# First version of a hand-synchronised macaron block: two dequantised FFN halves around a software-pipelined 16-head attention with hi/lo split operands

A Trainium2 kernel in raw Bass, reviewed for correctness before it was run.

## The reference

~~~python
import numpy as np
import jax
import jax.numpy as jnp
def _softmax(x, axis=-1):
    return jax.nn.softmax(x, axis=axis)
def _gelu(x):
    return jax.nn.gelu(x, approximate=True)
def _silu(x):
    return jax.nn.silu(x)
def _sigmoid(x):
    return jax.nn.sigmoid(x)
def _layernorm(x, axis=-1, eps=1e-05):
    m = jnp.mean(x, axis=axis, keepdims=True)
    v = jnp.var(x, axis=axis, keepdims=True)
    return (x - m) / jnp.sqrt(v + eps)
def _scatter_add(tgt, idx, src, axis=0):
    return tgt.at[idx].add(src)
def _segment_sum(src, seg, n):
    return jax.ops.segment_sum(src, seg, n)
kernel_name = 'mk_macaron_d1_jaxref_r8_3cca5e'
def setup_inputs(seed: int=0):
    np.random.seed(seed)
    _w = jnp.asarray
    def _L0_attn_setup():
        import jax, jax.numpy as jnp
        import numpy as np
        N_HEAD = 16
        D_K = 64
        D_V = 64
        EMBED = 128
        BATCH = 4
        SEQ = 256
        key = jax.random.key(seed)
        ks = jax.random.split(key, 12)
        s = lambda d: 1.0 / np.sqrt(d)
        u = lambda k, shape, d: jax.random.uniform(k, shape, jnp.float32, -s(d), s(d))
        return {'z': jax.random.normal(ks[0], (BATCH, SEQ, EMBED), jnp.float32), 'wq': u(ks[1], (EMBED, D_K), D_K), 'wk': u(ks[2], (EMBED, D_K), D_K), 'wv': u(ks[3], (EMBED, D_V), D_V), 'fcq_w': u(ks[4], (D_K, N_HEAD * D_K), D_K), 'fcq_b': u(ks[5], (N_HEAD * D_K,), N_HEAD * D_K), 'fck_w': u(ks[6], (D_K, N_HEAD * D_K), D_K), 'fck_b': u(ks[7], (N_HEAD * D_K,), N_HEAD * D_K), 'fcv_w': u(ks[8], (D_V, N_HEAD * D_V), D_V), 'fcv_b': u(ks[9], (N_HEAD * D_V,), N_HEAD * D_V), 'fco_w': u(ks[10], (N_HEAD * D_V, EMBED), EMBED), 'fco_b': u(ks[11], (EMBED,), EMBED)}
    _L0_attn_in = _L0_attn_setup()
    def _L0_ffn_setup():
        import jax, jax.numpy as jnp
        import numpy as np
        DIM = 128
        HIDDEN = 384
        SCALE = 1.0 / 127.0
        def _dequant(w_int, dtype):
            return w_int.astype(dtype) * jnp.asarray(SCALE, dtype)
        key = jax.random.key(seed)
        k_x, k_g, k_u, k_d = jax.random.split(key, 4)
        x = jax.random.normal(k_x, (4, 256, DIM), dtype=jnp.float32)
        w_gate = jax.random.randint(k_g, (HIDDEN, DIM), -127, 128, dtype=jnp.int32)
        w_up = jax.random.randint(k_u, (HIDDEN, DIM), -127, 128, dtype=jnp.int32)
        w_down = jax.random.randint(k_d, (DIM, HIDDEN), -127, 128, dtype=jnp.int32)
        return {'x': x, 'w_gate': w_gate, 'w_up': w_up, 'w_down': w_down}
    _L0_ffn_in = _L0_ffn_setup()
    _d = {'L0_attn_z': _L0_attn_in['z'], 'L0_attn_wq': _L0_attn_in['wq'], 'L0_attn_wk': _L0_attn_in['wk'], 'L0_attn_wv': _L0_attn_in['wv'], 'L0_attn_fcq_w': _L0_attn_in['fcq_w'], 'L0_attn_fcq_b': _L0_attn_in['fcq_b'], 'L0_attn_fck_w': _L0_attn_in['fck_w'], 'L0_attn_fck_b': _L0_attn_in['fck_b'], 'L0_attn_fcv_w': _L0_attn_in['fcv_w'], 'L0_attn_fcv_b': _L0_attn_in['fcv_b'], 'L0_attn_fco_w': _L0_attn_in['fco_w'], 'L0_attn_fco_b': _L0_attn_in['fco_b'], 'L0_ffn_w_gate': _L0_ffn_in['w_gate'], 'L0_ffn_w_up': _L0_ffn_in['w_up'], 'L0_ffn_w_down': _L0_ffn_in['w_down']}
    _x0 = _d['L0_attn_z']
    _d['L0_attn_z'] = jax.random.normal(jax.random.fold_in(jax.random.key(seed), 1), (1, 2048, 128), dtype=_x0.dtype)
    del _x0
    return _d
def reference(L0_attn_z, L0_attn_wq, L0_attn_wk, L0_attn_wv, L0_attn_fcq_w, L0_attn_fcq_b, L0_attn_fck_w, L0_attn_fck_b, L0_attn_fcv_w, L0_attn_fcv_b, L0_attn_fco_w, L0_attn_fco_b, L0_ffn_w_gate, L0_ffn_w_up, L0_ffn_w_down):
    def _L0_attn_ref(z, wq, wk, wv, fcq_w, fcq_b, fck_w, fck_b, fcv_w, fcv_b, fco_w, fco_b):
        import jax, jax.numpy as jnp
        import numpy as np
        N_HEAD = 16
        D_K = 64
        D_V = 64
        EMBED = 128
        BATCH = 4
        SEQ = 256
        b, n, _ = z.shape
        scale = jnp.sqrt(jnp.float32(D_K))
        q = z @ wq @ fcq_w + fcq_b
        k = z @ wk @ fck_w + fck_b
        v = z @ wv @ fcv_w + fcv_b
        q = q.reshape(b, n, N_HEAD, D_K)
        k = k.reshape(b, n, N_HEAD, D_K)
        v = v.reshape(b, n, N_HEAD, D_V)
        scores = jnp.einsum('bihd,bjhd->bhij', q, k) / scale
        attn = jax.nn.softmax(scores, axis=-1)
        out = jnp.einsum('bhij,bjhd->bihd', attn, v)
        out = out.reshape(b, n, N_HEAD * D_V)
        return out @ fco_w + fco_b
    def _L0_ffn_ref(x, w_gate, w_up, w_down):
        import jax, jax.numpy as jnp
        import numpy as np
        DIM = 128
        HIDDEN = 384
        SCALE = 1.0 / 127.0
        def _dequant(w_int, dtype):
            return w_int.astype(dtype) * jnp.asarray(SCALE, dtype)
        wg = _dequant(w_gate, x.dtype)
        wu = _dequant(w_up, x.dtype)
        wd = _dequant(w_down, x.dtype)
        gate = jnp.einsum('bsd,hd->bsh', x, wg)
        up = jnp.einsum('bsd,hd->bsh', x, wu)
        h = jax.nn.silu(gate) * up
        return jnp.einsum('bsh,dh->bsd', h, wd)
    x = L0_attn_z
    x = x + 0.5 * _L0_ffn_ref(_layernorm(x, axis=-1), L0_ffn_w_gate, L0_ffn_w_up, L0_ffn_w_down)
    x = x + _L0_attn_ref(_layernorm(x, axis=-1), L0_attn_wq, L0_attn_wk, L0_attn_wv, L0_attn_fcq_w, L0_attn_fcq_b, L0_attn_fck_w, L0_attn_fck_b, L0_attn_fcv_w, L0_attn_fcv_b, L0_attn_fco_w, L0_attn_fco_b)
    x = x + 0.5 * _L0_ffn_ref(_layernorm(x, axis=-1), L0_ffn_w_gate, L0_ffn_w_up, L0_ffn_w_down)
    return x
_drawn_inputs = setup_inputs
def setup_inputs(seed=0):
    import zlib
    import numpy as np
    out = dict(_drawn_inputs(seed))
    spreads = {}
    factors = {'L0_attn_wq': 8.0,
     'L0_attn_wk': 8.0,
     'L0_attn_wv': 8.0,
     'L0_attn_fcq_w': 8.0,
     'L0_attn_fcq_b': 8.0,
     'L0_attn_fck_w': 8.0,
     'L0_attn_fck_b': 200.0,
     'L0_attn_fcv_w': 8.0,
     'L0_attn_fcv_b': 64.0,
     'L0_attn_fco_w': 8.0,
     'L0_attn_fco_b': 200.0}
    for name, (base, spread) in spreads.items():
        noise = np.random.default_rng([zlib.crc32(name.encode()), seed]).standard_normal(out[name].shape)
        drawn = base * np.exp(spread * noise) if base else spread * noise
        out[name] = jnp.asarray(drawn.astype(out[name].dtype))
    for name, factor in factors.items():
        out[name] = (out[name] * factor).astype(out[name].dtype)
    return out
~~~

## The kernel

A first version; none has passed the check yet.

The kernel runs the whole block in raw Bass on five engine streams: layer norm, SwiGLU FFN, 16-head attention over 2048 tokens, then the second FFN. Q and K are held as float32r hi/lo pairs so that the scores keep near-fp32 accuracy. The negated row maxima enter the score matmul through two extra contraction rows. Attention is a rolled loop of 512 steps with a short prologue and epilogue, in which the next head's projections, the maxima two blocks ahead and the output product run as side jobs. Each V projection is folded with its slice of the output projection into one matrix per head.

~~~python
from contextlib import ExitStack
import concourse.bass as bass
from concourse import mybir
F32 = mybir.dt.float32
F32R = mybir.dt.float32r
F16 = mybir.dt.float16
I32 = mybir.dt.int32
ALU = mybir.AluOpType
ACT = mybir.ActivationFunctionType
AXX = mybir.AxisListType.X
P = 128
SEQ, EMBED, HIDDEN = 2048, 128, 384
HEADS, DK = 16, 64
EPS = 1e-5
SCALE = 1.0 / 127.0
T_RANGE = 4096.0
TILES = SEQ // P
QB = 512
NQB = SEQ // QB
TPB = QB // P
KPS = 2
SPB = TILES // KPS
HC = HIDDEN // P
G_ALL = HEADS * NQB
STEPS = G_ALL * SPB
AHEAD = 2
LAG = 3
PAIR = 2 * NQB * SPB
FIRST = 6
ROUNDS = HEADS // 2 - 1
RING = 4
FFN_ORDER = [("T", 0), ("T", 1), ("H", 0), ("T", 2), ("H", 1), ("D", 0), ("T", 3), ("H", 2), ("D", 1),
             ("H", 3), ("D", 2), ("D", 3)]
def side_jobs(t):
    g, j = divmod(t, SPB)
    h, b = divmod(g, NQB)
    jobs = []
    if j == 1 and g + 1 < G_ALL:
        jobs.append(("maxima", g + 1, 0))
    if j % 2 == 0 and h + 1 < HEADS and b < 2:
        jobs.append(("k" if b == 0 else "q", h + 1, j // 2))
    if j == 3 and g >= 1:
        jobs.append(("sums", g - 1, 0))
    if j == 5 and g >= 1:
        jobs.append(("out", g - 1, 0))
    return jobs
def has_scores(t):
    return t < STEPS
def has_product(t):
    return LAG <= t < STEPS + LAG
def has_maxima(t):
    return t < STEPS - AHEAD * SPB
SIDE_PER_PAIR = sum(len(side_jobs(PAIR + t)) for t in range(PAIR))
CHAIN_PER_PAIR = 2 * (NQB + NQB) + 2 * (2 * NQB)
class Turn:
    def __init__(self, local, turn, absolute):
        self.local = local
        self.turn = turn
        self.absolute = absolute
    def value(self, n, per_pair):
        return n if self.turn is None else self.turn * per_pair + n
    def t(self, offset=0):
        return self.value(self.local + offset, PAIR)
def run_steps(engine, step):
    for n in range(FIRST):
        step(Turn(n, None, n))
    with engine.Fori(0, ROUNDS) as turn:
        for n in range(FIRST, FIRST + PAIR):
            step(Turn(n, turn, n + PAIR))
    for n in range(ROUNDS * PAIR + FIRST, STEPS + SPB):
        step(Turn(n, None, n))
class Count:
    def __init__(self, per_pair):
        self.n = 0
        self.per_pair = per_pair
        self.entered = None
    def add(self, at):
        if at.turn is not None and self.entered is None:
            self.entered = self.n
        if at.turn is None and self.entered is not None:
            assert self.n == self.entered + self.per_pair, (self.n, self.entered, self.per_pair)
            self.n = self.entered + ROUNDS * self.per_pair
            self.entered = None
        self.n += 1
    def value(self, at, n=None):
        return at.value(self.n if n is None else n, self.per_pair)
def build(nc, z, wq, wk, wv, fcq_w, fcq_b, fck_w, fck_b, fcv_w, fcv_b, fco_w, fco_b, w_gate, w_up, w_down,
          out):
    ctx = ExitStack()
    with ctx:
        def sb(name, shape, dt=F32):
            return ctx.enter_context(nc.sbuf_tensor(name, shape, dt))
        def sem(name):
            return ctx.enter_context(nc.semaphore(name))
        X = sb("X", [P, TILES, EMBED])
        XN = sb("XN", [P, TILES, EMBED])
        XT = sb("XT", [P, SEQ])
        OUT = XN
        stats = sb("stats", [P, TILES, 6])
        meanvar = sb("meanvar", [P, TILES, 2])
        std = sb("std", [P, TILES])
        rstd = sb("rstd", [P, TILES])
        ident = sb("ident", [P, P])
        ones = sb("ones", [P, P])
        ones16 = sb("ones16", [P, 32], F16)
        quarter = sb("quarter", [P, 2])
        epsc = sb("epsc", [P, 1])
        w_int = sb("w_int", [P, 3, HIDDEN], I32)
        w_deq = sb("w_deq", [P, 3, HIDDEN])
        w_t = sb("w_t", [P, 3, HIDDEN])
        work = sb("work", [P, 2 * HC * QB])
        hT = work[:, :].rearrange("p (r c q) -> p r c q", r=2, c=HC)
        Pf = work[:, 0:2 * KPS * QB].rearrange("p (r n) -> p r n", r=2)
        sg = sb("sg", [P, 2, QB])
        w_in = sb("w_in", [P, 3, 2, DK])
        fqk = sb("fqk", [P, 2 * HEADS * DK])
        fq, fk = (fqk[:, i * HEADS * DK:(i + 1) * HEADS * DK].rearrange("p (h d) -> p h d", h=HEADS)
                  for i in range(2))
        Pl = fqk[:, :].bitcast(F16).rearrange("p (r n) -> p r n", r=RING)
        fv = sb("fv", [DK, HEADS * DK])
        fvT = sb("fvT", [P, HEADS // 2, 2, DK])
        fo_u = sb("fo_u", [P, HEADS // 2 * EMBED])
        fo = fo_u[:, :].rearrange("p (c e) -> p c e", e=EMBED)
        U, sums = fo_u[:, 0:QB], fo_u[:, QB:2 * QB]
        b_rows = sb("b_rows", [HEADS, 4, DK])
        bv_rows = sb("bv_rows", [HEADS // 2, P])
        bo_row = sb("bo_row", [1, EMBED])
        bqk = sb("bqk", [P, HEADS, 2])
        bh = sb("bh", [P, 2])
        bv = sb("bv", [P, HEADS // 2])
        W4 = sb("W4", [P, HEADS, 4, DK], F32R)
        Wh = sb("Wh", [P, 4, 2, DK], F32R)
        TQ = sb("TQ", [P, SEQ], F32R)
        TK = sb("TK", [P, SEQ], F32R)
        TV = sb("TV", [P, SEQ])
        TT = sb("TT", [P, TILES, 2, DK], F16)
        amax = sb("amax", [P, 1])
        asafe = sb("asafe", [P, 1])
        arec = sb("arec", [P, 1])
        ascale = sb("ascale", [P, 1])
        aback = sb("aback", [P, 1])
        GG = sb("GG", [P, HEADS * EMBED])
        bout = sb("bout", [P, EMBED])
        KK = [sb(f"KK{i}", [P, SEQ], F32R) for i in range(2)]
        K1 = [sb(f"K1{i}", [P, SEQ], F32R) for i in range(2)]
        QQ = [sb(f"QQ{i}", [P, SEQ], F32R) for i in range(2)]
        QL = [sb(f"QL{i}", [P, SEQ], F32R) for i in range(2)]
        pm = sb("pm", [P, 2, TPB, TILES // TPB])
        nmax = sb("nmax", [P, TPB])
        nm_parts = sb("nm_parts", [P, 2, TPB])
        nm_rows = sb("nm_rows", [2 * TPB, P])
        Ph = sb("Ph", [P, RING, KPS * QB], F16)
        rsum = sb("rsum", [P, TPB])
        banks = ctx.enter_context(nc.psum_tensor("banks", [P, 8, QB], F32))
        S = [banks[:, 0:2, :], banks[:, 2:4, :]]
        MB, SIDE, UB, SUMB = (banks[:, i, :] for i in range(4, 8))
        gate_banks = [banks[:, 0, :], banks[:, 1, :]]
        up_banks = [banks[:, 2, :], banks[:, 3, :]]
        gen_banks = [banks[:, i, :] for i in range(4, 8)]
        x_in = [sem(f"x_in{i}") for i in range(NQB)]
        wffn_in, watt_in, wfc_in = sem("wffn_in"), sem("watt_in"), sem("wfc_in")
        zeroed, const_ready = sem("zeroed"), sem("const_ready")
        dve_chain = sem("dve_chain")
        deq_ready = sem("deq_ready")
        stats_ready, std_ready, xn_ready = sem("stats_ready"), sem("std_ready"), sem("xn_ready")
        gen_full, gen_free = sem("gen_full"), sem("gen_free")
        gate_full, silu_ready = sem("gate_full"), sem("silu_ready")
        up_full, h_ready = sem("up_full"), sem("h_ready")
        tv_ready, bout_ready, x_biased = sem("tv_ready"), sem("bout_ready"), sem("x_biased")
        first_max_full, first_max_free = sem("first_max_full"), sem("first_max_free")
        scores_ready, exp_done, lo_ready, product_done = (
            sem("scores_ready"), sem("exp_done"), sem("lo_ready"), sem("product_done"))
        max_full, max_free = sem("max_full"), sem("max_free")
        side_full, side_free = sem("side_full"), sem("side_free")
        u_free = sem("u_free")
        nm_ready, nm_rows_ready, nm_written = sem("nm_ready"), sem("nm_rows_ready"), sem("nm_written")
        dve_loop = sem("dve_loop")
        weights_ready = sem("weights_ready")
        out_ready, stored = sem("out_ready"), sem("stored")
        W_FILLS = 5
        FFN_FILLS = 2 * NQB
        block = ctx.enter_context(nc.Block())
        def write_maxima_rows(sp, g, count):
            sp.wait_ge(nm_rows_ready, count)
            ql = QL[g // NQB % 2]
            b = g % NQB
            sp.dma_start(ql[DK:DK + 2, QB * b:QB * (b + 1)].bitcast(F32), nm_rows[:, :]).then_inc(nm_written, 16)
        def n_of(at, g):
            return g if at.turn is None else g - 2 * NQB
        def head_of(at, h):
            return h if at.turn is None else at.turn * 2 + (h - 2)
        def evacuate_k(h, b, full, link_):
            own = slice(QB * b, QB * (b + 1))
            kk, k1 = KK[h % 2], K1[h % 2]
            nc.vector.tensor_scalar(k1[0:DK, own], full[0:DK, :], bh[0:DK, 1:2], None, ALU.add)
            link_(nc.vector.tensor_scalar(kk[:, own], full, bh[:, 1:2], None, ALU.add))
            return nc.vector.scalar_tensor_tensor(kk[DK:P, own], full[DK:P, :], bh[DK:P, 1:2],
                                                  kk[DK:P, own].bitcast(F32), ALU.add, ALU.subtract)
        def evacuate_q(h, b, full, link_):
            own = slice(QB * b, QB * (b + 1))
            qq, ql = QQ[h % 2], QL[h % 2]
            link_(nc.vector.tensor_scalar(qq[:, own], full, bh[:, 0:1], None, ALU.add))
            return nc.vector.scalar_tensor_tensor(ql[0:DK, own], full[0:DK, :], bh[0:DK, 0:1],
                                                  qq[0:DK, own].bitcast(F32), ALU.add, ALU.subtract)
        def negate_maxima(g, link_):
            link_(nc.vector.tensor_reduce(nmax[:, :], pm[:, g % 2, :, :], AXX, ALU.max, negate=True))
            link_(nc.vector.tensor_copy(nm_parts[:, 0, :].bitcast(F32R), nmax[:, :]))
            return nc.vector.tensor_tensor(nm_parts[:, 1, :].bitcast(F32R), nmax[:, :], nm_parts[:, 0, :],
                                           ALU.subtract)
        @block.sync
        def _(sp):
            z_view = z.rearrange("o (b t p) d -> b p (o t) d", p=P, t=TPB)
            for b in range(NQB):
                sp.dma_start(X[:, TPB * b:TPB * (b + 1), :], z_view[b]).then_inc(x_in[b], 16)
            for i, w in enumerate((wq, wk, wv)):
                for twice in range(2):
                    sp.dma_start(w_in[:, i, twice, :], w).then_inc(watt_in, 16)
            for g in range(1):
                write_maxima_rows(sp, g, g + 1)
            with sp.Fori(0, ROUNDS) as turn:
                for g in range(1, 1 + 2 * NQB):
                    write_maxima_rows(sp, g, turn * (2 * NQB) + (g + 1))
            for g in range(1 + ROUNDS * 2 * NQB, G_ALL):
                write_maxima_rows(sp, g, g + 1)
            out_view = out.rearrange("o (b t p) d -> b p (o t) d", p=P, t=TPB)
            for b in range(NQB):
                sp.wait_ge(out_ready, b + 1)
                sp.dma_start(out_view[b], OUT[:, TPB * b:TPB * (b + 1), :]).then_inc(stored, 16)
            sp.wait_ge(stored, 16 * NQB)
        @block.gpsimd
        def _(pool):
            nc.gpsimd.memset(ident[:, :], 0.0).then_inc(zeroed, 1)
            pool.wait_ge(zeroed, 1)
            nc.gpsimd.affine_select(out=ident[:, :], in_=ident[:, :], compare_op=ALU.not_equal, fill=1.0,
                                    base=0, pattern=[[-1, P]], channel_multiplier=1).then_inc(const_ready, 1)
            nc.gpsimd.memset(ones[:, :], 1.0)
            nc.gpsimd.memset(ones16[:, :], 1.0)
            nc.gpsimd.memset(quarter[:, :], 1.0 / 32.0)
            for i in range(2):
                nc.gpsimd.memset(QL[i][DK:P, :].bitcast(F32), 0.0)
                nc.gpsimd.memset(K1[i][DK:P, :].bitcast(F32), 0.0).then_inc(zeroed, 1)
            pool.wait_ge(zeroed, 3)
            for i in range(2):
                nc.gpsimd.memset(K1[i][DK:DK + 2, :].bitcast(F32), 1.0).then_inc(const_ready, 1)
            pool.wait_ge(bout_ready, 1)
            pool.wait_ge(xn_ready, 2 * NQB)
            for t in range(TILES):
                nc.gpsimd.tensor_tensor(X[:, t, :], X[:, t, :], bout[:, :], ALU.add).then_inc(x_biased, 1)
            def step(at):
                t = at.absolute
                if not has_scores(t):
                    return
                pool.wait_ge(exp_done, at.t(1))
                if t >= RING:
                    pool.wait_ge(product_done, at.t(1 - RING))
                nc.gpsimd.tensor_tensor(Pl[:, t % RING, :], Pf[:, t % 2, :], Ph[:, t % RING, :],
                                        ALU.subtract).then_inc(lo_ready, 1)
            run_steps(nc.gpsimd, step)
        @block.scalar
        def _(act):
            for i, w in enumerate((w_gate, w_up)):
                act.dma_start(w_int[:, i, :].rearrange("p (c d) -> p c d", c=HC),
                              w.rearrange("(c p) d -> p c d", p=P)).then_inc(wffn_in, 16)
            act.dma_start(w_int[:, 2, :], w_down).then_inc(wffn_in, 16)
            for rows, w in ((b_rows[:, 0, :], fcq_b), (b_rows[:, 1, :], fcq_b),
                            (b_rows[:, 2, :], fck_b), (b_rows[:, 3, :], fck_b)):
                act.dma_start(rows, w.rearrange("(h d) -> h d", d=DK)).then_inc(wfc_in, 16)
            act.dma_start(bv_rows[:, :], fcv_b.rearrange("(h d) -> h d", d=P)).then_inc(wfc_in, 16)
            act.dma_start(bo_row[:, :], fco_b.rearrange("(o d) -> o d", o=1)).then_inc(wfc_in, 16)
            act.dma_start(fv[:, :], fcv_w).then_inc(wfc_in, 16)
            act.dma_start(fo[:, :, :], fco_w.rearrange("(c p) e -> p c e", p=P)).then_inc(wfc_in, 16)
            for f, w in ((fq, fcq_w), (fk, fck_w)):
                for half in range(2):
                    act.dma_start(f[DK * half:DK * (half + 1), :, :].rearrange("p h d -> p (h d)"),
                                  w).then_inc(wfc_in, 16)
            def layer_norm(n):
                act.wait_ge(stats_ready, n + 1)
                nc.scalar.activation(std[:, :], meanvar[:, :, 1], ACT.Sqrt, bias=epsc[:, :]).then_inc(std_ready, 1)
            def ffn(n):
                for b in range(NQB):
                    for c in range(HC):
                        k = (n * NQB + b) * HC + c
                        act.wait_ge(gate_full, k + 1)
                        if k >= 2:
                            act.wait_ge(h_ready, k - 1)
                        nc.scalar.activation(sg[:, k % 2, :], gate_banks[k % 2], ACT.Silu).then_inc(silu_ready, 1)
            layer_norm(0)
            ffn(0)
            layer_norm(1)
            def step(at):
                t = at.absolute
                if not has_scores(t):
                    return
                act.wait_ge(scores_ready, at.t(1))
                if t >= RING:
                    act.wait_ge(product_done, at.t(1 - RING))
                scores = S[t % 2]
                nc.scalar.activation(Ph[:, t % RING, :].rearrange("p (k q) -> p k q", k=KPS), scores, ACT.Exp)
                if t >= 2:
                    act.wait_ge(lo_ready, at.t(-1))
                nc.scalar.activation(Pf[:, t % 2, :].rearrange("p (k q) -> p k q", k=KPS), scores,
                                     ACT.Exp).then_inc(exp_done, 1)
            run_steps(nc.scalar, step)
            layer_norm(2)
            ffn(1)
        @block.vector
        def _(dve):
            chained = [0]
            gen = [0]
            def link(ins):
                chained[0] += 1
                ins.then_inc(dve_chain, 1)
                dve.wait_ge(dve_chain, chained[0])
            def take():
                gen[0] += 1
                dve.wait_ge(gen_full, gen[0])
                return gen_banks[(gen[0] - 1) % 4]
            def layer_norm(n):
                for t in range(TILES):
                    if n == 0 and t % TPB == 0:
                        dve.wait_ge(x_in[t // TPB], 16)
                    last = nc.vector.bn_stats(stats[:, t, :], X[:, t, :])
                link(last)
                for t in range(TILES):
                    last = nc.vector.bn_aggr(meanvar[:, t, :], stats[:, t, :])
                last.then_inc(stats_ready, 1)
                dve.wait_ge(stats_ready, n + 1)
                dve.wait_ge(std_ready, n + 1)
                link(nc.vector.reciprocal(rstd[:, :], std[:, :]))
                for t in range(TILES):
                    ins = nc.vector.tensor_scalar(XN[:, t, :], X[:, t, :], meanvar[:, t, 0:1], rstd[:, t:t + 1],
                                                  ALU.subtract, ALU.mult)
                    if t % TPB == TPB - 1:
                        ins.then_inc(xn_ready, 1)
            def ffn(n):
                for what, b in FFN_ORDER:
                    if what == "T":
                        nc.vector.tensor_copy(XT[:, QB * b:QB * (b + 1)], take()).then_inc(gen_free, 1)
                    elif what == "H":
                        for c in range(HC):
                            k = (n * NQB + b) * HC + c
                            dve.wait_ge(up_full, k + 1)
                            dve.wait_ge(silu_ready, k + 1)
                            nc.vector.tensor_tensor(hT[:, b % 2, c, :], up_banks[k % 2], sg[:, k % 2, :],
                                                    ALU.mult).then_inc(h_ready, 1)
                    else:
                        full = take().rearrange("p (t d) -> p t d", t=TPB)
                        own = slice(TPB * b, TPB * (b + 1))
                        ins = nc.vector.scalar_tensor_tensor((X if n == 0 else OUT)[:, own, :], full, 0.5,
                                                             X[:, own, :], ALU.mult, ALU.add)
                        ins.then_inc(gen_free, 1)
                        if n == 1:
                            dve.wait_ge(gen_free, gen[0])
                            nc.vector.tensor_copy(rsum[:, 0:1], epsc[:, :]).then_inc(out_ready, 1)
            nc.vector.memset(epsc[:, :], EPS).then_inc(dve_chain, 1)
            chained[0] += 1
            dve.wait_ge(wffn_in, 16 * 3)
            for i in range(3):
                nc.vector.tensor_scalar(w_deq[:, i, :], w_int[:, i, :], SCALE, None, ALU.mult).then_inc(deq_ready, 1)
            layer_norm(0)
            for i in range(3):
                nc.vector.tensor_copy(w_t[:, i, :], take()[:, 0:HIDDEN]).then_inc(gen_free, 1)
            full = take()
            nc.vector.tensor_scalar(bqk[:, :, 0], full[:, 0:HEADS], DK ** -0.5, None, ALU.mult)
            nc.vector.tensor_copy(bqk[:, :, 1], full[:, HEADS:2 * HEADS])
            nc.vector.tensor_copy(bv[:, :], full[:, 2 * HEADS:2 * HEADS + HEADS // 2]).then_inc(gen_free, 1)
            full = take().rearrange("p (c d) -> p c d", c=HEADS // 2)
            nc.vector.tensor_copy(fvT[:, :, 0, :], full)
            nc.vector.tensor_copy(fvT[:, :, 1, :], full).then_inc(gen_free, 1)
            ffn(0)
            layer_norm(1)
            for i, (f, scale) in enumerate(((fq, DK ** -0.5), (fk, 1.0))):
                link(nc.vector.tensor_scalar(W4[:, :, 2 * i, :], f[:, :, :], scale, None, ALU.mult))
                link(nc.vector.scalar_tensor_tensor(W4[:, :, 2 * i + 1, :], f[:, :, :], scale,
                                                    W4[:, :, 2 * i, :].bitcast(F32), ALU.mult, ALU.subtract))
            for b in range(NQB):
                nc.vector.tensor_copy(XT[:, QB * b:QB * (b + 1)], take()).then_inc(gen_free, 1)
            for twice in range(2):
                nc.vector.tensor_copy(Wh[:, :, twice, :], W4[:, 0, :, :].bitcast(F32))
            link(nc.vector.tensor_copy(bh[:, :], bqk[:, 0, :]))
            for T in (TK, TQ):
                for b in range(NQB):
                    full, own = take(), slice(QB * b, QB * (b + 1))
                    link(nc.vector.tensor_copy(T[:, own], full))
                    nc.vector.tensor_tensor(T[DK:P, own], full[DK:P, :], T[DK:P, own].bitcast(F32),
                                            ALU.subtract).then_inc(gen_free, 1)
            for b in range(NQB):
                evacuate_k(0, b, take(), link).then_inc(gen_free, 1)
            for b in range(NQB):
                evacuate_q(0, b, take(), link).then_inc(gen_free, 1)
            for i in range(AHEAD * TPB * 2):
                tile, half = divmod(i, 2)
                g, tile = divmod(tile, TPB)
                dve.wait_ge(first_max_full, i + 1)
                nc.vector.reduce_max(pm[:, g, tile, 2 * half:2 * half + 2], S[i % 2], AXX).then_inc(first_max_free, 1)
            dve.wait_ge(first_max_free, AHEAD * TPB * 2)
            negate_maxima(0, link).then_inc(nm_ready, 1)
            nc.vector.tensor_copy(nm_rows[:, :], take()[0:2 * TPB, 0:P]).then_inc(nm_rows_ready, 1)
            dve.wait_ge(nm_rows_ready, 1)
            nc.vector.tensor_copy(rsum[:, 0:1], epsc[:, :]).then_inc(gen_free, 1)
            for b in range(NQB):
                ins = nc.vector.tensor_copy(TV[:, QB * b:QB * (b + 1)], take())
                ins.then_inc(gen_free, 1)
            dve.wait_ge(gen_free, gen[0])
            link(nc.vector.tensor_reduce(amax[:, :], TV[:, :], AXX, ALU.max, apply_absolute_value=True))
            link(nc.vector.tensor_scalar(asafe[:, :], amax[:, :], 1e-30, None, ALU.max))
            link(nc.vector.reciprocal(arec[:, :], asafe[:, :]))
            link(nc.vector.tensor_scalar(ascale[:, :], arec[:, :], T_RANGE, None, ALU.mult))
            link(nc.vector.tensor_scalar(aback[:, :], asafe[:, :], 1.0 / T_RANGE, None, ALU.mult))
            nc.vector.tensor_scalar(TV[:, :], TV[:, :], ascale[:, :], None, ALU.mult).then_inc(tv_ready, 1)
            half_tiles = TILES // 2
            for i in range(2):
                full = take().rearrange("p (t d) -> p t d", t=half_tiles)
                own = slice(half_tiles * i, half_tiles * (i + 1))
                link(nc.vector.tensor_copy(TT[:, own, 0, :], full))
                nc.vector.tensor_tensor(TT[:, own, 1, :], full, TT[:, own, 0, :], ALU.subtract).then_inc(gen_free, 1)
            for i in range(4):
                nc.vector.tensor_scalar(GG[:, QB * i:QB * (i + 1)], take(), aback[:, :], None,
                                        ALU.mult).then_inc(gen_free, 1)
            nc.vector.tensor_copy(bout[:, :], take()[:, 0:EMBED]).then_inc(gen_free, 1)
            dve.wait_ge(gen_free, gen[0])
            nc.vector.tensor_copy(rsum[:, 0:1], epsc[:, :]).then_inc(bout_ready, 1)
            side = Count(SIDE_PER_PAIR)
            chain = Count(CHAIN_PER_PAIR)
            def step(at):
                t = at.absolute
                g, j = divmod(t, SPB)
                b = g % NQB
                def loop_link(ins):
                    chain.add(at)
                    ins.then_inc(dve_loop, 1)
                    dve.wait_ge(dve_loop, chain.value(at))
                if j == LAG and g >= 1 and g - 1 < G_ALL:
                    dve.wait_ge(product_done, at.t(-LAG))
                    nc.vector.tensor_copy(U[:, :], UB)
                    nc.vector.tensor_copy(sums[:, :], SUMB).then_inc(u_free, 1)
                if has_maxima(t):
                    for i in range(2):
                        dve.wait_ge(max_full, at.value(2 * at.local + i + 1, 2 * PAIR))
                        chunk = 2 * (j % 2) + i
                        nc.vector.reduce_max(pm[:, g % 2, j // 2, chunk:chunk + 1], MB, AXX).then_inc(max_free, 1)
                if j == 0 and g + 1 < G_ALL:
                    if g >= 1:
                        dve.wait_ge(max_free, at.value(2 * at.local, 2 * PAIR))
                    negate_maxima(g + 1, loop_link).then_inc(nm_ready, 1)
                for job, n, i in side_jobs(t):
                    side.add(at)
                    dve.wait_ge(side_full, side.value(at))
                    if job == "maxima":
                        dve.wait_ge(nm_written, at.value(16 * n_of(at, n), 16 * 2 * NQB))
                        nc.vector.tensor_copy(nm_rows[:, :], SIDE[0:2 * TPB, 0:P]).then_inc(nm_rows_ready, 1)
                        dve.wait_ge(nm_rows_ready, at.value(n_of(at, n) + 1, 2 * NQB))
                        nc.vector.tensor_copy(amax[:, :], epsc[:, :]).then_inc(side_free, 1)
                    elif job == "k":
                        evacuate_k(n, i, SIDE, loop_link).then_inc(side_free, 1)
                    elif job == "q":
                        evacuate_q(n, i, SIDE, loop_link).then_inc(side_free, 1)
                    elif job == "sums":
                        nc.vector.reciprocal(rsum[:, :], SIDE[:, 0:2 * TPB].rearrange("p (t o) -> p t o", o=2)[:, :, 0]
                                             ).then_inc(side_free, 1)
                    else:
                        dve.wait_ge(side_free, side.value(at, side.n - 1))
                        if g == 1:
                            dve.wait_ge(x_biased, TILES)
                        for q in range(TPB):
                            tile = TPB * (n % NQB) + q
                            ins = nc.vector.scalar_tensor_tensor(X[:, tile, :], SIDE[:, P * q:P * (q + 1)],
                                                                 rsum[:, q:q + 1], X[:, tile, :], ALU.mult, ALU.add)
                        ins.then_inc(side_free, 1)
                if b == 2 and j == SPB - 1 and g // NQB + 2 < HEADS or t == 2:
                    ahead = 1 if t == 2 else g // NQB + 2
                    own = bass.ds(head_of(at, ahead), 1)
                    for twice in range(2):
                        nc.vector.tensor_copy(Wh[:, :, twice, :],
                                              W4[:, own, :, :].bitcast(F32).rearrange("p o a d -> p (o a) d"))
                    ins = nc.vector.tensor_copy(bh[:, :], bqk[:, own, :].rearrange("p o a -> p (o a)"))
                    ins.then_inc(weights_ready, 1)
            run_steps(nc.vector, step)
            dve.wait_ge(side_free, side.n)
            layer_norm(2)
            ffn(1)
        @block.tensor
        def _(pe):
            gen = [0]
            def give():
                gen[0] += 1
                if gen[0] > 4:
                    pe.wait_ge(gen_free, gen[0] - 4)
                return gen_banks[(gen[0] - 1) % 4]
            def transpose(to, of):
                k, m = of.shape
                return nc.tensor.transpose(to, of, ident[0:k, 0:k])
            def block_transposes(n, b):
                full = give()
                pe.wait_ge(xn_ready, n * NQB + b + 1)
                for i in range(TPB):
                    last = transpose(full[:, P * i:P * (i + 1)], XN[:, TPB * b + i, :])
                last.then_inc(gen_full, 1)
            def ffn(n, emptied):
                blocks_emptied = {}
                done = emptied
                for what, b in FFN_ORDER:
                    if what == "T":
                        block_transposes(2 * n if n else 0, b)
                        done += 1
                        blocks_emptied[b] = done
                    elif what == "H":
                        pe.wait_ge(gen_free, blocks_emptied[b])
                        for c in range(HC):
                            k = (n * NQB + b) * HC + c
                            if k >= 2:
                                pe.wait_ge(h_ready, k - 1)
                            for full, w, done_sem in ((gate_banks, 0, gate_full), (up_banks, 1, up_full)):
                                nc.tensor.matmul(full[k % 2], w_t[:, w, P * c:P * (c + 1)],
                                                 XT[:, QB * b:QB * (b + 1)], start=True, stop=True
                                                 ).then_inc(done_sem, 1)
                    else:
                        full = give()
                        done += 1
                        pe.wait_ge(h_ready, (n * NQB + b + 1) * HC)
                        for i in range(TPB):
                            for c in range(HC):
                                last = nc.tensor.matmul(full[:, P * i:P * (i + 1)],
                                                        hT[:, b % 2, c, P * i:P * (i + 1)],
                                                        w_t[:, 2, P * c:P * (c + 1)], start=c == 0, stop=c == HC - 1)
                        last.then_inc(gen_full, 1)
            def project(full, parts, T, b):
                for i in range(2):
                    last = nc.tensor.matmul(full, Wh[:, parts + i, :, :].rearrange("p a d -> p (a d)"),
                                            T[:, QB * b:QB * (b + 1)], start=i == 0, stop=i == 1)
                return last
            pe.wait_ge(const_ready, 1)
            for i in range(3):
                full = give()
                pe.wait_ge(deq_ready, i + 1)
                for c in range(HC):
                    last = transpose(full[:, P * c:P * (c + 1)], w_deq[:, i, P * c:P * (c + 1)])
                last.then_inc(gen_full, 1)
            full = give()
            pe.wait_ge(wfc_in, 16 * 12)
            transpose(full[:, 0:HEADS], b_rows[:, 0:2, :].rearrange("p a d -> p (a d)"))
            transpose(full[:, HEADS:2 * HEADS], b_rows[:, 2:4, :].rearrange("p a d -> p (a d)"))
            transpose(full[:, 2 * HEADS:2 * HEADS + HEADS // 2], bv_rows[:, :]).then_inc(gen_full, 1)
            full = give()
            for c in range(HEADS // 2):
                last = transpose(full[:, DK * c:DK * (c + 1)], fv[:, P * c:P * (c + 1)])
            last.then_inc(gen_full, 1)
            pe.wait_ge(gen_free, 3)
            ffn(0, W_FILLS)
            for b in range(NQB):
                block_transposes(1, b)
            base = gen[0]
            pe.wait_ge(watt_in, 16 * 6)
            def input_projection(i):
                for b in range(NQB):
                    full = give()
                    pe.wait_ge(gen_free, base - NQB + b + 1)
                    nc.tensor.matmul(full, w_in[:, i, :, :].rearrange("p a d -> p (a d)"),
                                     XT[:, QB * b:QB * (b + 1)], start=True, stop=True).then_inc(gen_full, 1)
            input_projection(1)
            input_projection(0)
            for parts, T, before in ((2, TK, base + NQB), (0, TQ, base + 2 * NQB)):
                for b in range(NQB):
                    full = give()
                    pe.wait_ge(gen_free, before - NQB + NQB - (NQB - 1 - b))
                    project(full, parts, T, b).then_inc(gen_full, 1)
            pe.wait_ge(gen_free, gen[0])
            for i in range(AHEAD * TPB * 2):
                tile, half = divmod(i, 2)
                if i >= 2:
                    pe.wait_ge(first_max_free, i - 1)
                for c in range(2):
                    keys = QB * (2 * half + c)
                    last = nc.tensor.matmul(S[i % 2][:, c, :], QQ[0][:, P * tile:P * (tile + 1)],
                                            KK[0][:, keys:keys + QB], start=True, stop=True)
                last.then_inc(first_max_full, 1)
            full = give()
            pe.wait_ge(nm_ready, 1)
            transpose(full[0:2 * TPB, 0:P], nm_parts[:, :, :].rearrange("p a t -> p (a t)")).then_inc(gen_full, 1)
            input_projection(2)
            pe.wait_ge(tv_ready, 1)
            for i in range(2):
                full = give()
                for t in range(TILES // 2):
                    tile = TILES // 2 * i + t
                    last = transpose(full[:, DK * t:DK * (t + 1)], TV[0:DK, P * tile:P * (tile + 1)])
                last.then_inc(gen_full, 1)
            for i in range(4):
                full = give()
                for k in range(4):
                    h = 4 * i + k
                    rows = slice(DK * (h % 2), DK * (h % 2 + 1))
                    last = nc.tensor.matmul(full[:, P * k:P * (k + 1)],
                                            fvT[rows, h // 2, :, :].rearrange("p a d -> p (a d)"),
                                            fo[rows, h // 2, :], start=True, stop=True)
                last.then_inc(gen_full, 1)
            full = give()
            for c in range(HEADS // 2):
                nc.tensor.matmul(full[:, 0:EMBED], bv[:, c:c + 1].to_broadcast([P, P]), fo[:, c, :],
                                 start=c == 0, stop=False)
            nc.tensor.matmul(full[:, 0:EMBED], ones[0:1, :], bo_row[:, :], start=False, stop=True
                             ).then_inc(gen_full, 1)
            pe.wait_ge(gen_free, gen[0])
            pe.wait_ge(first_max_free, AHEAD * TPB * 2)
            pe.wait_ge(const_ready, 3)
            side = Count(SIDE_PER_PAIR)
            def maxima(at, i):
                t = at.absolute
                g, j = divmod(t, SPB)
                gm = g + AHEAD
                hm, bm = divmod(gm, NQB)
                tile = TPB * bm + j // 2
                keys = QB * (2 * (j % 2) + i)
                if t > 0 or i > 0:
                    pe.wait_ge(max_free, at.value(2 * at.local + i, 2 * PAIR))
                nc.tensor.matmul(MB, QQ[hm % 2][:, P * tile:P * (tile + 1)], KK[hm % 2][:, keys:keys + QB],
                                 start=True, stop=True).then_inc(max_full, 1)
            def step(at):
                t = at.absolute
                g, j = divmod(t, SPB)
                b, h = g % NQB, g // NQB
                if has_scores(t):
                    if j == 0:
                        pe.wait_ge(nm_written, at.value(16 * (n_of(at, g) + 1), 16 * 2 * NQB))
                    if t >= 2:
                        pe.wait_ge(exp_done, at.t(-1))
                    cols = slice(QB * b, QB * (b + 1))
                    for k in range(KPS):
                        tile = KPS * j + k
                        keys = slice(P * tile, P * (tile + 1))
                        nc.tensor.matmul(S[t % 2][:, k, :], KK[h % 2][:, keys], QQ[h % 2][:, cols],
                                         start=True, stop=False)
                        last = nc.tensor.matmul(S[t % 2][:, k, :], K1[h % 2][:, keys], QL[h % 2][:, cols],
                                                start=False, stop=True)
                    last.then_inc(scores_ready, 1)
                if has_maxima(t):
                    if b == 2 and j == 0:
                        pe.wait_ge(side_free, side.value(at))
                    maxima(at, 0)
                if has_product(t):
                    s = t - LAG
                    js = s % SPB
                    pe.wait_ge(lo_ready, at.t(1 - LAG))
                    if js == 0 and s >= SPB:
                        pe.wait_ge(u_free, at.value(n_of(at, s // SPB), 2 * NQB))
                    for k in range(KPS):
                        tile = KPS * js + k
                        nc.tensor.matmul(UB, TT[:, tile, :, :].rearrange("p a d -> p (a d)"),
                                         Ph[:, s % RING, QB * k:QB * (k + 1)], start=js == 0 and k == 0, stop=False,
                                         skip_group_check=True)
                    for k in range(KPS):
                        tile = KPS * js + k
                        nc.tensor.matmul(UB[DK * k:DK * (k + 1), :], TT[:, tile, 0, :],
                                         Pl[:, s % RING, QB * k:QB * (k + 1)], start=False, stop=js == SPB - 1,
                                         skip_group_check=True)
                    for i in range(4):
                        part = (Ph, Pl)[i // 2]
                        last = nc.tensor.matmul(SUMB[32 * i:32 * (i + 1), :], ones16[:, :],
                                                part[:, s % RING, QB * (i % 2):QB * (i % 2 + 1)],
                                                start=js == 0, stop=js == SPB - 1)
                    last.then_inc(product_done, 1)
                if has_maxima(t):
                    maxima(at, 1)
                for job, n, i in side_jobs(t):
                    if side.n:
                        pe.wait_ge(side_free, side.value(at))
                    side.add(at)
                    if job == "maxima":
                        pe.wait_ge(nm_ready, at.value(n_of(at, n) + 1, 2 * NQB))
                        last = transpose(SIDE[0:2 * TPB, 0:P], nm_parts[:, :, :].rearrange("p a t -> p (a t)"))
                    elif job in "kq":
                        if job == "k" and i == 0:
                            pe.wait_ge(weights_ready, at.value(n - (0 if at.turn is None else 2), 2))
                        last = project(SIDE, 2 if job == "k" else 0, TK if job == "k" else TQ, i)
                    elif job == "sums":
                        pe.wait_ge(u_free, at.value(n_of(at, n) + 1, 2 * NQB))
                        for q in range(TPB):
                            last = nc.tensor.matmul(SIDE[:, 2 * q:2 * q + 2], sums[:, P * q:P * (q + 1)],
                                                    quarter[:, :], start=True, stop=True)
                    else:
                        head = head_of(at, n // NQB)
                        for q in range(TPB):
                            last = nc.tensor.matmul(SIDE[:, P * q:P * (q + 1)], U[:, P * q:P * (q + 1)],
                                                    GG[:, bass.ds(head * EMBED, EMBED)], start=True, stop=True)
                    last.then_inc(side_full, 1)
            run_steps(nc.tensor, step)
            pe.wait_ge(side_free, side.n)
            ffn(1, gen[0])
_INPUTS = ("z", "wq", "wk", "wv", "fcq_w", "fcq_b", "fck_w", "fck_b", "fcv_w", "fcv_b", "fco_w", "fco_b")
_FFN = ("w_gate", "w_up", "w_down")
def kernel(**inputs):
    import numpy as np
    import concourse.bacc as bacc
    from concourse.bass_utils import run_bass_kernel_spmd
    nc = bacc.Bacc("TRN2", target_bir_lowering=False, num_devices=1)
    arrays, args = {}, {}
    for name in _INPUTS + _FFN:
        a = np.ascontiguousarray(inputs[("L0_attn_" if name in _INPUTS else "L0_ffn_") + name])
        arrays[f"in_{name}"] = a
        args[name] = nc.dram_tensor(f"in_{name}", a.shape, mybir.dt.from_np(a.dtype), kind="ExternalInput").ap()
    args["out"] = nc.dram_tensor("out", (1, SEQ, EMBED), F32, kind="ExternalOutput").ap()
    build(nc, **args)
    result = run_bass_kernel_spmd(nc, [arrays], core_ids=[0])
    return result.results[0]["out"]
~~~

## The check

The check is the build for the chip, then a run in the instruction-level simulator with its race detector on. The run must end, and the outputs must be finite and agree with the reference within bounds. The ways it can end:

A. it passes
B. a data race: two accesses to the same memory (SBUF, PSUM or DRAM) that nothing orders, a PSUM bank conflict among them
C. a semaphore race: a wait that different increments can meet, or an increment or clear that is not ordered with a wait and can change what the wait sees
D. deadlock or hang: instructions wait on each other for ever, whether the build finds the cycle, the simulator stops, or the run times out
E. NaN or inf turns up in an output or on the way
F. wrong values: finite, but they differ from the reference by more than the check allows
G. a read of memory that was never written or still holds another tile's data, or an access out of bounds
H. the build refuses the kernel: no space, an operand or instruction that the hardware rules do not allow, or a check of the builder such as low-precision accumulation
I. the chip stops the program with an error

## The review, before the run

**Constants written by GpSimd (least trusted).** The Pool stream raises `const_ready` to 1 on the `affine_select` for `ident`. Only after that does it issue the memsets of `ones`, `ones16`, `quarter`, `QL` and `K1`. Values 2 and 3 come from the last two `K1` memsets.

PE waits `pe.wait_ge(const_ready, 1)` at the start and `pe.wait_ge(const_ready, 3)` only just before the step loop. Two accesses fall between those waits:
- The bias fill runs `nc.tensor.matmul(full[:, 0:EMBED], ones[0:1, :], bo_row[:, :], ...)` before the wait for 3. PE's other waits there (`gen_free`, `tv_ready`, `nm_ready`, `first_max_free`) come from DVE, and nothing behind them has waited on a later Pool instruction. The memset of `ones` and this read are unordered.
- SP's first `write_maxima_rows` writes `QL[0][64:66, 0:512]` after `nm_rows_ready` reaches 1. That chain is DVE, PE, DVE and carries only `const_ready` 1. Pool's `memset(QL[i][DK:P, :])` covers the same bytes, so the two writes are unordered.

In elapsed time the memsets finish far earlier, but no semaphore says so. From g = 1 on, the DMA follows PE's wait for 3 and is ordered.

**X between `ffn(0)` and `layer_norm(1)`.** The D steps write `X` and raise `gen_free`; with n == 0 DVE never waits on it. D0 (fill 9) is covered, because PE's `give()` for fill 13 waits for 9. D1, D2 and D3 are not covered before `bn_stats` reads them. The Trainium skill's VectorE page says the drain does not make a same-engine read-after-write safe. The code adds `link` elsewhere, and waits on `side_free` before `layer_norm(2)`.

**Step 0 of the loop.** `side_jobs(0)` returns `("k", 1, 0)`, since j = 0, b = 0, h = 0. PE then waits `weights_ready` ≥ 1. The only increment is in DVE's step, first at `t == 2`. DVE's step 0 already waits `side_full` ≥ 1, which PE raises after that projection. PE waits on DVE's step 2 and DVE waits on PE's step 0, so this is a certain deadlock if the run gets that far. It comes after the unordered accesses above.

**Closed suspicions.**
- DMA totals match: `wfc_in` 12×16, `wffn_in` 3×16, `watt_in` 6×16. Each `x_in[b]` has one DMA.
- Fills before the step loop number 1–45 on both sides: base = 17, TK 18–21, TQ 22–25, K 26–29, Q 30–33.
- FFN: `sg`, gate and up banks are held by `h_ready` k-1. `hT[b%2]` is reused only after D(b-2) was taken.
- `if g == 1: dve.wait_ge(x_biased, TILES)` is never emitted, because `absolute` is 70 or more inside the loop. Order still follows through Pool's later `lo_ready`, PE, then `product_done`.
- `side.n` is stale at PE's first job after the loop (t = 454). `max_free` ≥ 909 orders that SIDE write behind DVE's earlier read.
- Aliases: `Pl` over `fqk`, `U`/`sums` over `fo_u` and `Pf` over `work` all follow their last earlier reader.
- PSUM: the four `SUMB` groups sit in separate quadrants. `UB` has one start per group; `skip_group_check` is justified.
- Numerics: 32 identical rows times 1/32 gives the sum. `T_RANGE` 4096 fits fp16. `GG` carries `aback`, and duplicated rows add the hi and lo halves.
- SBUF comes to about 211,016 bytes per partition, under roughly 212,992.
- The `[2, 512]` destination against the `[8, 128]` source has matching element order; whether the builder accepts the shapes is a small risk.

A detector that follows semaphore order should report an unordered pair in the preamble before the loop can hang. If it judges only overlap in time, the hang comes first.

Chances: A 2%, B 55%, C 3%, D 32%, E 1%, F 2%, G 1%, H 4%, I 0%.

Forecast: B

## The result

The version failed with a data race.

~~~text
RaceCondition: Serialization hazard (Pool instruction with Q7 core 4 writing SBUF partitions 64-79 then Pool instruction with Q7 core 0 writing SBUF partitions 64-79): the earlier instruction is Pool instruction #10 and engine Pool is only synchronized with Pool instructions through #5 when the current instruction issues; two Q7 cores both reading, or both writing, the same 16 SBUF partitions at the same time can corrupt data and hang the Pool engine (seen on trn2 hardware). Make the Pool engine wait for the earlier instruction's completion before it issues the current one.
Earlier instruction:
I-137 :  PL Memset out=[dt.float32@quarter_set:[[2, 128], [1, 2]]] mode=Const constant=1023410176 
Current instruction:
I-138 :  PL Memset out=[dt.float32@QL0_set+131072:[[2048, 64], [1, 2048]]] mode=Const constant=0 
~~~

## The repair

A later version passed the same check. Against the failing version:

~~~diff
--- before.py
+++ after.py
@@ -159,7 +159,7 @@
         gen_banks = [banks[:, i, :] for i in range(4, 8)]
         x_in = [sem(f"x_in{i}") for i in range(NQB)]
         wffn_in, watt_in, wfc_in = sem("wffn_in"), sem("watt_in"), sem("wfc_in")
-        zeroed, const_ready = sem("zeroed"), sem("const_ready")
+        const_ready = sem("const_ready")
         dve_chain = sem("dve_chain")
         deq_ready = sem("deq_ready")
         stats_ready, std_ready, xn_ready = sem("stats_ready"), sem("std_ready"), sem("xn_ready")
@@ -189,6 +189,12 @@
             return g if at.turn is None else g - 2 * NQB
         def head_of(at, h):
             return h if at.turn is None else at.turn * 2 + (h - 2)
+        def stage_weights(head):
+            own = bass.ds(head, 1)
+            for twice in range(2):
+                nc.vector.tensor_copy(Wh[:, :, twice, :],
+                                      W4[:, own, :, :].bitcast(F32).rearrange("p o a d -> p (o a) d"))
+            return nc.vector.tensor_copy(bh[:, :], bqk[:, own, :].rearrange("p o a -> p (o a)"))
         def evacuate_k(h, b, full, link_):
             own = slice(QB * b, QB * (b + 1))
             kk, k1 = KK[h % 2], K1[h % 2]
@@ -215,6 +221,7 @@
             for i, w in enumerate((wq, wk, wv)):
                 for twice in range(2):
                     sp.dma_start(w_in[:, i, twice, :], w).then_inc(watt_in, 16)
+            sp.wait_ge(const_ready, 11)
             for g in range(1):
                 write_maxima_rows(sp, g, g + 1)
             with sp.Fori(0, ROUNDS) as turn:
@@ -229,19 +236,19 @@
             sp.wait_ge(stored, 16 * NQB)
         @block.gpsimd
         def _(pool):
-            nc.gpsimd.memset(ident[:, :], 0.0).then_inc(zeroed, 1)
-            pool.wait_ge(zeroed, 1)
-            nc.gpsimd.affine_select(out=ident[:, :], in_=ident[:, :], compare_op=ALU.not_equal, fill=1.0,
-                                    base=0, pattern=[[-1, P]], channel_multiplier=1).then_inc(const_ready, 1)
-            nc.gpsimd.memset(ones[:, :], 1.0)
-            nc.gpsimd.memset(ones16[:, :], 1.0)
-            nc.gpsimd.memset(quarter[:, :], 1.0 / 32.0)
+            def fill(ins, n):
+                ins.then_inc(const_ready, 1)
+                pool.wait_ge(const_ready, n)
+            fill(nc.gpsimd.memset(ident[:, :], 0.0), 1)
+            fill(nc.gpsimd.affine_select(out=ident[:, :], in_=ident[:, :], compare_op=ALU.not_equal, fill=1.0,
+                                         base=0, pattern=[[-1, P]], channel_multiplier=1), 2)
+            fill(nc.gpsimd.memset(ones[:, :], 1.0), 3)
+            fill(nc.gpsimd.memset(ones16[:, :], 1.0), 4)
+            fill(nc.gpsimd.memset(quarter[:, :], 1.0 / 32.0), 5)
             for i in range(2):
-                nc.gpsimd.memset(QL[i][DK:P, :].bitcast(F32), 0.0)
-                nc.gpsimd.memset(K1[i][DK:P, :].bitcast(F32), 0.0).then_inc(zeroed, 1)
-            pool.wait_ge(zeroed, 3)
-            for i in range(2):
-                nc.gpsimd.memset(K1[i][DK:DK + 2, :].bitcast(F32), 1.0).then_inc(const_ready, 1)
+                fill(nc.gpsimd.memset(QL[i][DK:P, :].bitcast(F32), 0.0), 6 + 3 * i)
+                fill(nc.gpsimd.memset(K1[i][DK:P, :].bitcast(F32), 0.0), 7 + 3 * i)
+                fill(nc.gpsimd.memset(K1[i][DK:DK + 2, :].bitcast(F32), 1.0), 8 + 3 * i)
             pool.wait_ge(bout_ready, 1)
             pool.wait_ge(xn_ready, 2 * NQB)
             for t in range(TILES):
@@ -368,6 +375,7 @@
             nc.vector.tensor_copy(fvT[:, :, 0, :], full)
             nc.vector.tensor_copy(fvT[:, :, 1, :], full).then_inc(gen_free, 1)
             ffn(0)
+            dve.wait_ge(gen_free, gen[0])
             layer_norm(1)
             for i, (f, scale) in enumerate(((fq, DK ** -0.5), (fk, 1.0))):
                 link(nc.vector.tensor_scalar(W4[:, :, 2 * i, :], f[:, :, :], scale, None, ALU.mult))
@@ -375,9 +383,7 @@
                                                     W4[:, :, 2 * i, :].bitcast(F32), ALU.mult, ALU.subtract))
             for b in range(NQB):
                 nc.vector.tensor_copy(XT[:, QB * b:QB * (b + 1)], take()).then_inc(gen_free, 1)
-            for twice in range(2):
-                nc.vector.tensor_copy(Wh[:, :, twice, :], W4[:, 0, :, :].bitcast(F32))
-            link(nc.vector.tensor_copy(bh[:, :], bqk[:, 0, :]))
+            link(stage_weights(0))
             for T in (TK, TQ):
                 for b in range(NQB):
                     full, own = take(), slice(QB * b, QB * (b + 1))
@@ -415,7 +421,8 @@
                 link(nc.vector.tensor_copy(TT[:, own, 0, :], full))
                 nc.vector.tensor_tensor(TT[:, own, 1, :], full, TT[:, own, 0, :], ALU.subtract).then_inc(gen_free, 1)
             for i in range(4):
-                nc.vector.tensor_scalar(GG[:, QB * i:QB * (i + 1)], take(), aback[:, :], None,
+                own = GG[:, :].rearrange("p (a k r e) -> p a k r e", a=2, k=4, r=2)[:, i // 2, :, i % 2, :]
+                nc.vector.tensor_scalar(own, take().rearrange("p (k e) -> p k e", k=4), aback[:, :], None,
                                         ALU.mult).then_inc(gen_free, 1)
             nc.vector.tensor_copy(bout[:, :], take()[:, 0:EMBED]).then_inc(gen_free, 1)
             dve.wait_ge(gen_free, gen[0])
@@ -467,14 +474,9 @@
                             ins = nc.vector.scalar_tensor_tensor(X[:, tile, :], SIDE[:, P * q:P * (q + 1)],
                                                                  rsum[:, q:q + 1], X[:, tile, :], ALU.mult, ALU.add)
                         ins.then_inc(side_free, 1)
-                if b == 2 and j == SPB - 1 and g // NQB + 2 < HEADS or t == 2:
-                    ahead = 1 if t == 2 else g // NQB + 2
-                    own = bass.ds(head_of(at, ahead), 1)
-                    for twice in range(2):
-                        nc.vector.tensor_copy(Wh[:, :, twice, :],
-                                              W4[:, own, :, :].bitcast(F32).rearrange("p o a d -> p (o a) d"))
-                    ins = nc.vector.tensor_copy(bh[:, :], bqk[:, own, :].rearrange("p o a -> p (o a)"))
-                    ins.then_inc(weights_ready, 1)
+                if b == 2 and j == SPB - 1 and g // NQB + 2 < HEADS:
+                    stage_weights(head_of(at, g // NQB + 2)).then_inc(weights_ready, 1)
+            stage_weights(1).then_inc(weights_ready, 1)
             run_steps(nc.vector, step)
             dve.wait_ge(side_free, side.n)
             layer_norm(2)
@@ -529,7 +531,7 @@
                     last = nc.tensor.matmul(full, Wh[:, parts + i, :, :].rearrange("p a d -> p (a d)"),
                                             T[:, QB * b:QB * (b + 1)], start=i == 0, stop=i == 1)
                 return last
-            pe.wait_ge(const_ready, 1)
+            pe.wait_ge(const_ready, 2)
             for i in range(3):
                 full = give()
                 pe.wait_ge(deq_ready, i + 1)
@@ -588,13 +590,14 @@
             for i in range(4):
                 full = give()
                 for k in range(4):
-                    h = 4 * i + k
+                    h = 8 * (i // 2) + 2 * k + i % 2
                     rows = slice(DK * (h % 2), DK * (h % 2 + 1))
                     last = nc.tensor.matmul(full[:, P * k:P * (k + 1)],
                                             fvT[rows, h // 2, :, :].rearrange("p a d -> p (a d)"),
                                             fo[rows, h // 2, :], start=True, stop=True)
                 last.then_inc(gen_full, 1)
             full = give()
+            pe.wait_ge(const_ready, 11)
             for c in range(HEADS // 2):
                 nc.tensor.matmul(full[:, 0:EMBED], bv[:, c:c + 1].to_broadcast([P, P]), fo[:, c, :],
                                  start=c == 0, stop=False)
@@ -602,7 +605,6 @@
                              ).then_inc(gen_full, 1)
             pe.wait_ge(gen_free, gen[0])
             pe.wait_ge(first_max_free, AHEAD * TPB * 2)
-            pe.wait_ge(const_ready, 3)
             side = Count(SIDE_PER_PAIR)
             def maxima(at, i):
                 t = at.absolute
~~~

## Which parts matter

Each of these was run through the same check:

- only the part of the repair at lines 218 to 244 (from `for g in range(1):`) of the failing version: failed with a data race ("RaceCondition: Single-core race (core 0) / READ(ident) without proper synchronization with prior op WRITE(ident) which is Pool instruction #7, but this READ is only synchronized with Pool instructions through #5. / Prior Instruction I-133 :  PL TensorScalarAffineSelect out=[dt.float32@ident_set:[[128, 128], [1, 128]]] in=[R[Pool_val_1065353216_134], dt.float32@ident_set:[[128, 128], [1, 128]]] base=0 pattern=[[-1, 128]] channel_multiplier=1 compare_op=AluOpType.not_equal fill_value=nan  update:S[const_ready]++1")
- the repair without its part at lines 371 to 380 (from `layer_norm(1)`) of the failing version: failed with a data race ("RaceCondition: Single-core race (core 0) / READ(X) without proper synchronization with prior op WRITE(X) which is DVE instruction #80, but this READ is only synchronized with DVE instructions through #79. / Prior Instruction I-1696 : DVE TensorScalarPtr wait:S[gen_full]>=12 out=[dt.float32@X_set+1024:[[2048, 128], [1, 512]]] in=[dt.float32@banks_set+3584:[[4096, 128], [1, 512]], 0.5, dt.float32@X_set+1024:[[2048, 128], [1, 512]]] op0=AluOpType.mult reverse0=False op1=AluOpType.add reverse1=False apply_transpose=False is_tensor_scalar_addr=False is_scalar")
- the repair without its part at lines 418 to 477 (from `nc.vector.tensor_scalar(GG[:, QB * i:QB * (i + 1)], take(), aback[:, :`) of the failing version: deadlocked ("DeadlockException: Deadlock detected! / simulate(): machine quiescent with 35 timeline(s) still parked — deadlock: /   core 0 I-176: parked on SemWait { wait: SyncWait { sync_type: semaphore, id: 125, ant_name: Some("exp_done"), wait_mode: sem_ge_imm, wait_value: Some(2), wait_reg: None }, receive_overhead_ns: 35 }")
- the repair without its part at lines 532 to 591 (from `pe.wait_ge(const_ready, 1)`) of the failing version: failed with a data race ("RaceCondition: Single-core race (core 0) / READ(ident) without proper synchronization with prior op WRITE(ident) which is Pool instruction #7, but this READ is only synchronized with Pool instructions through #5. / Prior Instruction I-133 :  PL TensorScalarAffineSelect out=[dt.float32@ident_set:[[128, 128], [1, 128]]] in=[R[Pool_val_1065353216_134], dt.float32@ident_set:[[128, 128], [1, 128]]] base=0 pattern=[[-1, 128]] channel_multiplier=1 compare_op=AluOpType.not_equal fill_value=nan  update:S[const_ready]++1")
- the repair without its part at lines 598 to 605 (from `for c in range(HEADS // 2):`) of the failing version: failed with a data race ("RaceCondition: Single-core race (core 0) / READ(ones) without proper synchronization with prior op WRITE(ones) which is Pool instruction #8, but this READ is only synchronized with Pool instructions through #7. / Prior Instruction I-137 :  PL Memset wait:S[const_ready]>=2 out=[dt.float32@ones_set:[[128, 128], [1, 128]]] mode=Const constant=1065353216  update:S[const_ready]++1")
- only the part of the repair at lines 532 to 591 (from `pe.wait_ge(const_ready, 1)`) of the failing version: failed with a data race, as before

## Why

**The fault.** GpSimd builds its constants with these lines, in this order:

`nc.gpsimd.memset(ones[:, :], 1.0)`
`nc.gpsimd.memset(ones16[:, :], 1.0)`
`nc.gpsimd.memset(quarter[:, :], 1.0 / 32.0)`
`nc.gpsimd.memset(QL[i][DK:P, :].bitcast(F32), 0.0)`

The first three start at partition 0 and cover 128 partitions. At 16 partitions per Q7 core, partitions 64–79 fall to core 4 (64 / 16 = 4). The `QL` memset starts at partition `DK` = 64. The message prints it as `QL0_set+131072` with 2048 elements per partition, and 131072 / 2048 = 64. The message gives core 0 partitions 64–79 there, so the split counts from the instruction's own first partition.

Two different Q7 cores therefore write the same 16 partitions in back-to-back Pool instructions. The buffers do not overlap; the hazard is about which core works on which partitions, not about bytes.

**Why nothing orders them.** The last Pool wait before this point is `pool.wait_ge(zeroed, 1)`, met by the first memset of `ident`. That is the "through #5" of the message. Later runs number the `affine_select` #7. `ones`, `ones16` and `quarter` then follow as #8, #9 and #10. The memset of `quarter` carries no increment and Pool waits on nothing between it and the `QL0` memset. The steps from #7 to #10 draw no complaint because all start at partition 0 and keep the same core on the same partitions.

**What removes it.** The `fill` helper gives each constant instruction an increment of `const_ready` and makes Pool wait for it before the next. Pool now waits for count 5, the completion of `quarter`, before it issues the `QL0` memset. This is real ordering, so it cures the hazard.

The runs support this. With only the part at lines 218 to 244, the Pool message is gone and the failure becomes a read of `ident`. With only the part at 532 to 591, the failure stays as before.

By the same rule, the last `K1[i][DK:DK + 2, :]` memsets (start 64) and the 128-partition adds into `X` were also unordered in the failing version. Pool never waited for `const_ready` 3, and `bout_ready` did not carry it. `fill` closes that too; no run isolates it.

**Consequence of the repair itself.** `ident` is now complete at count 2, so PE's first wait had to go from 1 to 2. The two `READ(ident)` runs show the old number against the new count. They show no separate fault of the failing version, where count 1 was the `affine_select`.

**Other faults present, each shown by a run.**
- `dve.wait_ge(gen_free, gen[0])` after `ffn(0)`: without it, `bn_stats` reads `X` before the D2 write is ordered (`gen_full` ≥ 12, offset 1024 = tile 8).
- `pe.wait_ge(const_ready, 11)` before the bias fill: without it, PE's read of `ones` is unordered.
- `stage_weights(1).then_inc(weights_ready, 1)` before the loop lies in the part whose absence deadlocks. In the failing code PE's step 0 waits for `weights_ready`. DVE raises it at `t == 2`, after its own step 0 has waited for the `side_full` that PE raises only past that wait. The parked wait on `exp_done` ≥ 2 fits: the scores of step 1 are never issued.

**Unrelated or not settled.** Dropping `zeroed` and calling `stage_weights(0)` are tidying. The SP wait for 11 orders the `QL0` memset before the row DMA, but no run takes it out alone. The regrouping of heads in `GG` has two matching halves and no run isolates it. It keeps one parity, hence one half of the rows, per PSUM bank. Whether the check needs it is not shown.

A smaller cure of the printed message alone would be an increment on `quarter` and a Pool wait for it before `QL0`, with the counts renumbered (not run).

## On a chip

It could do harm on a chip: the tool message says that two Q7 cores writing the same 16 partitions at once can corrupt data and hang the Pool engine, seen on trn2 hardware. The Trainium skill's GPSIMD page agrees that consecutive Pool instructions are no barrier between cores and that each core starts the next as soon as its own share is done. How often these short memsets would really collide is not shown.

## The review in hindsight

The letter was right, and the review put its least trust in the right block, the GpSimd constants. It did not name the pair that was reported. It listed the sequence, "Only after that does it issue the memsets of `ones`, `ones16`, `quarter`, `QL` and `K1`", and then asked only which other engines read or write those buffers.

That took for granted that Pool instructions on disjoint buffers need no order among themselves. Comparing start partitions, `quarter[:, :]` at 0 and `QL[i][DK:P, :]` at 64, with no Pool wait between them, would have raised the question. The core numbering that settles it is in the tool message.

Three of its other findings were borne out by runs: `ones`, `X` after `ffn(0)`, and the `weights_ready` deadlock. One detail was wrong: "D1, D2 and D3 are not covered". D1 is covered, because DVE's wait for fill 13 follows PE's wait for `h_ready` 12, which the H3 products raise after D1. The run accordingly names the D2 write and says DVE was synchronised through the instruction before it.

## What to carry to other kernels

On GpSimd, compare the start partitions of instructions, adjacent or not, where no Pool wait between them covers the earlier one's completion, as well as their buffers. When the start changes, a different Q7 core may serve the same 16 partitions; where the two cores both read, or both write, them, Pool must wait for the earlier instruction's completion even if the bytes are disjoint. After adding increments to a shared semaphore, renumber every waiter on every engine: here PE's old wait for 1 became a race on `ident`.
